# A change to a kernel

A Trainium2 kernel in Tile. Each change is traced through the code before it is run; then its result is given, and at the end why.

## The inputs

The reference program's inputs, by name, type and shape:

~~~text
x: float32 [4, 256, 256]
ctx_512: float32 [4, 64, 64]
g_xattn: float32 [4]
g_ffn: float32 [4]
L0_xattn_Wq: float32 [2048, 256]
L0_xattn_w_kc_q: float32 [16, 128, 192]
L0_xattn_w_kc_kv: float32 [16, 128, 64]
L0_xattn_W_qr: float32 [16, 192, 64]
L0_xattn_W_kr: float32 [16, 64, 64]
L0_xattn_Wo: float32 [256, 2048]
L0_ffn_gate_w: float32 [16, 256]
L0_ffn_gate_b: float32 [16]
L0_ffn_w1: float32 [16, 176, 256]
L0_ffn_b1: float32 [16, 176]
L0_ffn_w2: float32 [16, 256, 176]
L0_ffn_b2: float32 [16, 256]
L0_ffn_w3: float32 [16, 176, 256]
L0_ffn_b3: float32 [16, 176]
L0_ffn_ws1: float32 [352, 256]
L0_ffn_bs1: float32 [352]
L0_ffn_ws2: float32 [256, 352]
L0_ffn_bs2: float32 [256]
L0_ffn_ws3: float32 [352, 256]
L0_ffn_bs3: float32 [352]
L1_xattn_Wq: float32 [2048, 256]
L1_xattn_w_kc_q: float32 [16, 128, 192]
L1_xattn_w_kc_kv: float32 [16, 128, 64]
L1_xattn_W_qr: float32 [16, 192, 64]
L1_xattn_W_kr: float32 [16, 64, 64]
L1_xattn_Wo: float32 [256, 2048]
L1_ffn_w1: float32 [1024, 256]
L1_ffn_b1: float32 [1024]
L1_ffn_w2: float32 [256, 1024]
L1_ffn_b2: float32 [256]
L2_xattn_Wq: float32 [256, 256]
L2_xattn_Wkv_expand: float32 [512, 64]
L2_xattn_Wout: float32 [256, 256]
L2_ffn_weight: float32 [256, 256]
L2_ffn_bias: float32 [256]
L3_xattn_Wq: float32 [256, 256]
L3_xattn_Wkv_expand: float32 [512, 64]
L3_xattn_Wout: float32 [256, 256]
L3_ffn_gate_w: float32 [256, 8]
L3_ffn_w_gate_up: float32 [8, 256, 1024]
L3_ffn_w_down: float32 [8, 512, 256]
L3_ffn_shared_gate_up: float32 [256, 1024]
L3_ffn_shared_down: float32 [512, 256]
~~~

## The kernel

This version passes the check below. Parts that the changes do not touch are left out, as marked.

~~~python
from contextlib import ExitStack, nullcontext
from itertools import chain, zip_longest
import numpy as np
import concourse.bass as bass
import concourse.tile as tile
from concourse import mybir
from concourse.masks import make_identity
from concourse._compat import with_exitstack
F32 = mybir.dt.float32
BF16 = mybir.dt.bfloat16
F16 = mybir.dt.float16
I32 = mybir.dt.int32
U32 = mybir.dt.uint32
AF = mybir.ActivationFunctionType
ALU = mybir.AluOpType
AX = mybir.AxisListType
P = 128
B, S, D = 4, 256, 256
T = B * S
NT = T // P
TH = 512
NG = T // TH
TPG = TH // P
L, DC = 64, 64
NH, DK, CQ, CQH, R = 16, 128, 192, 96, 64
NP = NH // 2
NQ = NH // 4
EPS = 1e-5
NEG = -1e30
LOWEST = -3e38
TAKEN = 3e38
ROUND = 12582912.0
# ... lines 33 to 35 left out
HS = 2 * F0
HS0 = [(f, min(P, HS - f)) for f in range(0, HS, P)]
K0 = 6
E3, F3 = 8, 512
K3 = 2
def _blocks(experts, keep, dense=0):
    rows = T * keep * (experts - dense) // experts
    return (rows + (experts - dense) * (P - 1)) // P
DENSE0 = 5
NB0, NB3 = _blocks(E0, K0, DENSE0), _blocks(E3, K3)
SURE0, SURE3 = 17, 20
PLACED = 100
LEAD = 6
W0U = 2 * FU0 + 4
W0D = 2 * D
W0, W3 = W0U + W0D, 4 * F3 + 4 * D
BIG = E3 * W3
X0W = E0 * W0
S13 = 11 * W0
HALF = 16384
EARLY3 = 4
HIDDEN = EARLY3 * W3
C_SLOTS = 3
AHEAD = 5
AT_ONCE = 400
PIECE = 512
PARTS0 = (0, P), (P, P), (2 * P, 64 + FR0)
FIXED = 2 * DC + 8 + 2 * E0 + E0 + 8 + 2 * E3 + 4 + NB0 + 8 + 2 * NT + L + 1 + 2 * len(HS0)
FIXED16 = P + NB0 + P + E0 * E0
@with_exitstack
def tile_flamingo(ctx: ExitStack, tc: tile.TileContext, a: dict, out: bass.AP):
    nc = tc.nc
    const = ctx.enter_context(tc.tile_pool(name="const", bufs=1))
    sb = ctx.enter_context(tc.tile_pool(name="sb", bufs=2))
    dram = ctx.enter_context(tc.tile_pool(name="dram", bufs=1, space=bass.MemoryType.DRAM))
    psum = ctx.enter_context(tc.tile_pool(name="psum", bufs=2, space=bass.MemoryType.PSUM))
    def ps_mm():
        return psum.tile([P, 512], F32, tag="mm", name="mm", bufs=4)
    def ps_wide():
        return psum.tile([P, 2, 512], F32, tag="wide", name="wide", bufs=2)
    def t4(shape, name, dtype=F32):
        return sb.tile(shape, dtype, tag="t4", name=name, bufs=6)
    def region(tag, cols, name):
        return sb.tile([P, cols], F32, tag=tag, name=name, bufs=1)
    class Carver:
        def __init__(self, *regions):
            self.left = list(regions)
        def __call__(self, shape, dtype=F32):
            n = int(np.prod(shape[1:]))
            words = n if dtype in (F32, I32) else (n + 1) // 2
            i = next(i for i, r in enumerate(self.left) if r.shape[1] >= words)
            cut = self.left[i][: shape[0], :words]
# ... lines 88 to 93 left out
                return cut.rearrange("p (a b c) -> p a b c", a=shape[1], b=shape[2])
            return cut
    def small(shape, name, bufs=3, dtype=F32):
        return sb.tile(shape, dtype, tag=name, name=name, bufs=bufs)
    def behind(later, sooner):
        tc.add_manual_dep(
            later.ins,
            sooner.ins.name,
            mybir.DependencyInfo(mybir.DependencyClass.NoSync, mybir.DependencyReason.DATA),
            reason="not sooner",
        )
    def side_by_side(products):
        last = None
        for product in products:
            with tc.high_priority(AT_ONCE) if last else nullcontext():
                made = product()
            if last:
                behind(made, last)
            last = made
        return last
    kept: dict = {}
    copies = [0]
    busy = [False]
    def evacuate(dst, src):
        copies[0] += 1
        if copies[0] % 2 or busy[0]:
            nc.scalar.copy(dst, src)
        else:
            kept["copied"] = nc.vector.tensor_copy(dst, src)
    stream = const.tile([P, NT, D], F32, tag="x", name="x")
    x = [stream[:, t, :] for t in range(NT)]
    big = const.tile([P, BIG], F32, tag="big", name="big")
    def load_x(t, engine):
        engine.dma_start(out=x[t], in_=a["x"][t * P : (t + 1) * P, :])
    for t in range(TPG):
        load_x(t, nc.scalar if t % 2 else nc.sync)
    ident = const.tile([P, P], F32, tag="ident", name="ident")
    make_identity(nc, ident)
    ones = const.tile([P, P], F32, tag="ones", name="ones")
    nc.gpsimd.memset(ones, 1.0)
    eps = const.tile([P, 1], F32, tag="eps", name="eps")
    nc.gpsimd.memset(eps, EPS)
    root = small([P, 1], "root", 1)
    nc.scalar.activation(root, eps, AF.Sqrt)
    fixed = const.tile([P, FIXED], F32, tag="fixed", name="fixed")
    fixed16 = const.tile([P, FIXED16], F16, tag="fixed16", name="fixed16")
    left, left16 = [fixed], [fixed16]
    def take(n, pieces=left):
        cut, pieces[0] = pieces[0][:, :n], pieces[0][:, n:]
        return cut
    ropek = take(2 * DC).rearrange("p (k d) -> p k d", k=2)
    gates = take(8)
    gate0 = take(2 * E0).rearrange("p (c e) -> p c e", c=2)
    gate0_b = take(E0)
    b1_1 = take(8)
    gate3 = take(2 * E3).rearrange("p (c e) -> p c e", c=2)
    which = take(4)
    block = take(NB0)
    full = take(8)
    number0, number3 = take(NT), take(NT)
    causal = take(L)
    spare = take(1)
    shared_b = take(2 * len(HS0)).rearrange("p (k f) -> p k f", k=2)
    place = take(P, left16)
    block16 = take(NB0, left16)
    before = take(P, left16)
    upto = take(E0 * E0, left16).rearrange("p (e f) -> p e f", e=E0)
    ones16 = const.tile([P, P], F16, tag="ones16", name="ones16")
    causal16 = const.tile([P, L], BF16, tag="causal16", name="causal16")
    ident16 = const.tile([P, P], BF16, tag="ident16", name="ident16")
    bd_k = const.tile([P, B, P], F32, tag="bd_k", name="bd_k")
    ctxT = const.tile([DC, B, 2, L], F32, tag="ctxT", name="ctxT")
    tg = const.tile([P, 8], F32, tag="tg", name="tg")
    def move(dst, src):
        return lambda: nc.sync.dma_start(out=dst, in_=src)
    def whole(src, parts=P):
        def pieces(w):
            n = src.shape[1]
            step = PIECE if paced[0] else n
            return [move(w[:parts, i : min(i + step, n)], src[:, i : min(i + step, n)]) for i in range(0, n, step)]
        return pieces
    def halves(src, n):
        def pieces(w):
            return [
                move(
                    w[:, : n * src.shape[1]].rearrange("p (c f) -> p c f", c=n),
                    src.rearrange("(c p) f -> p c f", p=P),
                )
            ]
        return pieces
    def head_attention(layer, quant):
        def pieces(w):
            made = whole(a[f"L{layer}_q_out"])(w)
            made.append(move(w[:DC, 1024:1536], a[f"L{layer}_kv"]))
            if quant:
                made.append(
                    move(
                        w[:, 1536:2048].rearrange("p (c d) -> p c d", c=2),
                        a["L2_weight"].rearrange("(c p) d -> p c d", p=P),
                    )
                )
            return made
# ... lines 196 to 207 left out
    at = [0, 0]
    def issue(upto=C_SLOTS):
        while at[0] < len(loads) and at[0] - at[1] < upto:
            name, pieces = loads[at[0]]
            w = sb.tile([P, 2048], F32, tag="C", name=f"w_{name}", bufs=C_SLOTS)
            waiting.extend((name, piece) for piece in pieces(w))
            loaded[name] = w
            at[0] += 1
        if not paced[0]:
            forward(len(waiting))
    def apart(load, after):
        tc.add_manual_dep(
            load.ins,
            after.ins.name,
            mybir.DependencyInfo(mybir.DependencyClass.Sync, mybir.DependencyReason.DATA),
            reason="not beside the loads ahead of it",
        )
    def forward(n, after=None):
        for _ in range(min(n, len(waiting))):
            load = waiting.pop(0)[1]()
            if after is not None:
                apart(load, after)
    def ready(name):
        while any(name == of for of, _ in waiting):
            forward(1)
        return loaded[name]
    def used(name):
        del loaded[name]
        at[1] += 1
        issue()
    def load_experts0(lo, hi):
        w = big[:, lo * W0 : hi * W0].rearrange("p (e n) -> p e n", n=W0)
        for name, at, n in (("w13", 0, W0U), ("w2", W0U, W0D)):
            nc.sync.dma_start(
                out=w[:, :, at : at + n],
                in_=a[f"L0_{name}"][:, lo * n : hi * n].rearrange("p (e n) -> p e n", n=n),
            )
    def load_experts3(lo, hi, after=None):
        for e in range(lo, hi):
            w = big[:, e * W3 : (e + 1) * W3]
            for name, at, n in (("w_gate_up", 0, 2), ("w_down", 4 * F3, 4)):
                src = a[f"L3_{name}"][e]
                ld = nc.sync.dma_start(
                    out=w[:, at : at + n * src.shape[1]].rearrange("p (c f) -> p c f", c=n),
                    in_=src.rearrange("(c p) f -> p c f", p=P),
                )
                if after is not None:
                    apart(ld, after)
    w_att = big[:, :HALF]
    weff0 = w_att[:, :6144].rearrange("p (c q k n) -> p c q k n", c=2, q=NQ, k=6)
    w_kv0, w_o0, w_rk0 = w_att[:, 6144:7168], w_att[:, 7168:11264], w_att[:, 11264:13312]
# ... lines 259 to 271 left out
    context = sb.tile([P, 512], F32, tag="low", name="context", bufs=1)
    ctx2, kvr = (context[:, i * B * DC : (i + 1) * B * DC].rearrange("p (b d) -> p b d", b=B) for i in range(2))
    nc.sync.dma_start(out=ctx2.rearrange("p b d -> p (b d)"), in_=a["ctx"])
    def prepare():
        work = t4([P, 1024], "work")
        bd_v = work[:, : B * P].rearrange("p (b l) -> p b l", b=B)
        rot = work[:, B * P : B * (P + DC)].rearrange("p (b d) -> p b d", b=B)
        nc.gpsimd.memset(bd_v, 0.0)
        hd = DC // 2
        cos_k = ropek[:, 0:1, :].to_broadcast([P, B, DC])
        nc.vector.tensor_tensor(kvr, ctx2, cos_k, ALU.mult)
        for lo, hi in ((0, hd), (hd, 0)):
            sin_k = ropek[:, 1:2, lo : lo + hd].to_broadcast([P, B, hd])
            nc.vector.tensor_tensor(rot[:, :, lo : lo + hd], ctx2[:, :, hi : hi + hd], sin_k, ALU.mult)
        nc.vector.tensor_tensor(kvr, kvr, rot, ALU.add)
# ... lines 287 to 294 left out
        nc.scalar.copy(bd_k.rearrange("p b l -> p (b l)"), ps)
        yield
        ps = ps_mm()
        for b in range(B):
            nc.tensor.transpose(ps[:DC, b * P : (b + 1) * P], ctx2[:, b, :], ident)
        nc.scalar.copy(ctxT.rearrange("d b j l -> d (b j l)"), ps[:DC, :])
        yield
        nc.vector.tensor_copy(causal16, causal)
        nc.vector.tensor_copy(ident16, ident)
        nc.vector.memset(ones16, 1.0)
        yield
        yield
        yield
        yield
        yield
        yield
        zeros = t4([P, 1024], "zeros")
        nc.gpsimd.memset(zeros, 0.0)
        for sums in sums0:
            for half in range(2):
                zeroed(sums[half * TH : (half + 1) * TH], zeros)
        for sums in sums0:
            zeroed(sums[T:], zeros)
        yield
    sums0 = [dram.tile([T + P, D], F32, tag="sums0", name="sums0")]
    def zeroed(rows, zeros):
        nc.sync.dma_start(out=rows.rearrange("(p r) d -> p (r d)", p=P), in_=zeros[:, : rows.shape[0] * D // P])
    def tiled(rows, layer):
        order = "(p t) d -> p t d" if layer == 0 else "(t p) d -> p t d"
        return rows[:T].rearrange(order, t=NT)
    def keep_rows(sums, layer):
        for t in range(NT):
            nc.sync.dma_start(out=tiled(sums, layer)[:, t, :], in_=x[t])
    def layernorm(g, scalar=False, after=()):
        mv = small([P, TPG, 2], "mv")
        for i in range(TPG):
            st = small([P, 6], "st")
            made = nc.vector.bn_stats(st, x[g * TPG + i])
            if after:
                behind(made, after[0])
            nc.vector.bn_aggr(mv[:, i, :], st)
        rstd = small([P, TPG], "rstd")
        made = nc.scalar.activation(rstd, mv[:, :, 1], AF.Sqrt, bias=eps)
        if after:
            behind(made, after[1])
        nc.vector.reciprocal(rstd, rstd)
        xn = []
        if scalar:
            shift = small([P, TPG], "shift")
            nc.vector.scalar_tensor_tensor(shift, mv[:, :, 0], -1.0, rstd, ALU.mult, ALU.mult)
        for i in range(TPG):
            n = sb.tile([P, D], F32, tag="xn", name="xn", bufs=AHEAD + 2)
            if scalar:
                nc.scalar.activation(n, x[g * TPG + i], AF.Identity, bias=shift[:, i : i + 1], scale=rstd[:, i : i + 1])
                xn.append(n)
                continue
            kept["normal"] = nc.vector.tensor_scalar(
                n, x[g * TPG + i], mv[:, i, 0:1], rstd[:, i : i + 1], ALU.subtract, ALU.mult
            )
            xn.append(n)
        return xn
    def transposed(tiles, dtype=F32):
        xT = sb.tile([P, 2, TH], dtype, tag="xT", name="xT", bufs=2)
        for c in range(2):
            ps = ps_mm()
            for i, n in enumerate(tiles):
                nc.tensor.transpose(ps[:, i * P : (i + 1) * P], n[:, c * P : (c + 1) * P], ident)
            evacuate(xT[:, c, :], ps)
        return xT
    def normalised():
        out = []
        for g in range(NG):
            xn = layernorm(g)
            out.append((transposed(xn), xn))
        return out
    def mm2(ps, w, xT):
        for c in range(2):
            nc.tensor.matmul(ps, w(c), xT[:, c, :], start=(c == 0), stop=(c == 1))
    def exponentials(e, src):
        groups, n = e.shape[1], e.shape[2]
        mx = sb.tile([P, 16], F32, tag="mx", name="mx", bufs=3)[:, :groups]
        nc.vector.tensor_reduce(mx, src, AX.X, ALU.max)
        nc.vector.tensor_tensor(e, src, mx.unsqueeze(2).to_broadcast([P, groups, n]), ALU.subtract)
        nc.scalar.activation(e, e, AF.Exp)
    def weights(e):
        groups, n = e.shape[1], e.shape[2]
        sm = sb.tile([P, 16], F32, tag="sm", name="sm", bufs=3)[:, :groups]
        nc.vector.tensor_reduce(sm, e, AX.X, ALU.add)
        nc.vector.reciprocal(sm, sm)
        nc.gpsimd.tensor_tensor(e, e, sm.unsqueeze(2).to_broadcast([P, groups, n]), ALU.mult)
    def softmax_inplace(e, src):
        exponentials(e, src)
        weights(e)
    def transposed_pairs(e):
        aT = t4([P, NP, P], "attnT")
        ev = e.rearrange("p h l -> p (h l)")
        for half in range(2):
            ps = ps_mm()
            for i in range(4):
                pr = half * 4 + i
                nc.tensor.transpose(ps[:, i * P : (i + 1) * P], ev[:, pr * P : (pr + 1) * P], ident)
            nc.scalar.copy(aT[:, half * 4 : half * 4 + 4, :].rearrange("p i t -> p (i t)"), ps)
        return aT
    def gated_add(t, ps, gate):
        return nc.vector.scalar_tensor_tensor(x[t], ps, gate, x[t], ALU.mult, ALU.add)
    def in_flight(scores, attend, gate, beside=iter(())):
        made, outs = {}, {}
        for i in range(NT + 3):
            next(beside, None)
            if i < NT:
                made[i] = scores(i)
            if i >= 3:
                gated_add(i - 3, outs.pop(i - 3)[:, :D], gate)
            if 1 <= i <= NT:
                weights(made[i - 1])
            if 2 <= i < NT + 2:
                outs[i - 2] = attend(i - 2, made.pop(i - 2))
    def paired(steps):
        for _ in steps:
            next(steps, None)
            yield
    def in_turn(n, first, second):
        pending = None
        for i in range(n):
            made = first(i)
            if pending is not None:
                second(i - 1, pending)
            pending = made
        second(n - 1, pending)
# ... lines 424 to 472 left out
    def fold_queries0(f):
# ... lines 474 to 476 left out
        for c in range(2):
            for up in range(2):
# ... lines 479 to 496 left out
                )
        used(f"L0_qk{f}")
    def fold_output(w_kv, parts):
        wvo = sb.tile([P, NP, D], F32, tag="wvo", name="wvo", bufs=1)
        kv = w_kv.rearrange("k (h d) -> k h d", h=NH)
        h0 = 0
        for part in parts:
            w_o, n, done = part()
            wo = w_o.rearrange("k (h o) -> k h o", h=n)
            for h in range(h0, h0 + n, 4):
# ... lines 507 to 517 left out
                if h == h0 + n - 4:
                    done()
                yield
            h0 += n
        return wvo
    def at_once(steps):
        while True:
            try:
                next(steps)
            except StopIteration as end:
                return end.value
    def streamed(name, cols, n):
        return [
            lambda i=i: (ready(f"{name}{i}")[:, :cols], n, lambda: used(f"{name}{i}")) for i in range(2)
        ]
    def latents():
        t = big[:, HALF:].rearrange("p (g r t) -> p g r t", g=NG, r=NP)
        return [t[:, g] for g in range(NG)]
# ... lines 536 to 554 left out
        def scores(t):
            if t % 2 == 0:
                values(t // 2)
            ps = ps_wide()
            products(ps, t)
            e = t4([P, NH, L], "attn")
            exponentials(e, ps.rearrange("p a (h l) -> p (a h) l", l=L))
            return e
        def attend(t, e):
            aT, vo = transposed_pairs(e), vos[t // 2]
            ps = ps_mm()
            for s in range(NP):
                nc.tensor.matmul(ps[:, :D], aT[:, s, :], vo[:, s, :], start=(s == 0), stop=(s == NP - 1))
            return ps
        in_flight(scores, attend, gate, beside)
    def attention0(gate):
        xT = [transposed(layernorm(0))]
        fold_queries0(0)
        after = kept["copied"], kept["folded"]
# ... lines 574 to 636 left out
        def finished(f, g):
            for up, ps in enumerate(sums.pop((f, g))):
                last.append(nc.scalar.copy(qcT[g][:, 2 * f + up, :], ps))
# ... lines 640 to 664 left out
        tc.add_manual_dep(
# ... lines 666 to 672 left out
        s2 = kept["s2"] = sb.tile([P, 768], F32, tag="hits", name="s2", bufs=1)
# ... lines 674 to 677 left out
        def products(ps, t):
            g, i = divmod(t, TPG)
            for pr in range(NP):
                q, a_ = divmod(pr, 2)
                nc.tensor.matmul(
                    ps[:, q // 2, q % 2 * 256 : (q % 2 + 1) * 256].rearrange("p (j a l) -> p j a l", j=2, a=2)[:, :, a_, :],
                    qcT[g][:, pr, i * P : (i + 1) * P],
                    bd_k[:, t // 2, :],
                    start=True,
                    stop=True,
                )
# ... lines 689 to 730 left out
                def part(i, j):
                    h = 4 * c + 2 * i + j
                    return nc.tensor.matmul(
                        ps[j * DC : (j + 1) * DC, i * D : (i + 1) * D],
                        folded[:, h8 * NP + h, :],
                        w_q[:, h, :],
                        start=True,
                        stop=True,
                    )
# ... lines 740 to 749 left out
        made = big[:, HALF:].rearrange("p (b c n) -> p b c n", b=B, c=2)
        for pr in pairs:
            pss = [ps_mm() for _ in range(2)]
            def part(c, j):
                rows = slice(j * DC, (j + 1) * DC)
                return nc.tensor.matmul(
                    pss[j][:, c * D : (c + 1) * D],
                    weff[rows, pr, c * P : (c + 1) * P],
                    bd_k[rows, :, j * L : (j + 1) * L],
                    start=True,
                    stop=True,
                )
# ... lines 762 to 774 left out
        def queries(g):
            xn = layernorm(g)
            yield
            xTs.append(transposed(xn))
            yield
        first = queries(0)
        next(first)
        keyed, last = with_keys(weff, range(NP - 3))
# ... lines 783 to 785 left out
        def direct(ps, t):
            g, i = divmod(t, TPG)
            for c in range(2):
                for a in range(2):
                    nc.tensor.matmul(
                        ps[:, a, :],
                        xTs[g][:, c, i * P : (i + 1) * P],
                        keyed[:, t // 2, c, a * 512 : (a + 1) * 512],
                        start=(c == 0),
                        stop=(c == 1),
                    )
# ... lines 797 to 810 left out
        for half in range(2):
# ... lines 812 to 839 left out
    def attention23(layer, gate, beside):
# ... lines 841 to 845 left out
        def queries(g):
            xn = layernorm(g, layer == 3)
            yield
            xT = transposed(xn)
            yield
            pss = [ps_mm() for _ in range(2)]
            for half, ps in enumerate(pss):
                mm2(ps, lambda c: w_q[:, c, half * P : (half + 1) * P], xT)
            for half, ps in enumerate(pss):
                nc.scalar.mul(xT[:, half, :], ps, 0.25)
            qT.append(xT)
        for _ in queries(0):
            pass
        def scores(t):
# ... lines 860 to 862 left out
            if masked:
                for a in range(2):
# ... lines 865 to 870 left out
                    )
            def part(half, a):
                rows = slice(a * L, (a + 1) * L)
                return nc.tensor.matmul(
                    ps[:, a, half * D : (half + 1) * D],
                    qT[g][rows, half, i * P : (i + 1) * P],
                    kbd[rows, half, t // 2].rearrange("p i l -> p (i l)"),
                    start=not masked,
                    stop=(half == 1 or not masked),
                )
# ... lines 881 to 897 left out
        def attend(t, e):
# ... lines 899 to 910 left out
            cT = sb.tile([P, 2 * P], F32, tag="xn", name="ctxTok", bufs=AHEAD + 2)
# ... lines 912 to 921 left out
    def beside2(keys):
        for i in range(NT + 3):
            if i == NT + 1:
                kept["rounded"] = rounded(0)
            next(keys, None)
            yield
    def keyed(layer, gate):
        beside = iter(())
        if layer == 2:
            values = region("wqk", 2048, "values")
            for _ in keys_values(2, region("weff", 2048, "kbd2"), values[:, :1024]):
                pass
            beside = beside2(keys_values(3, region("wvo", 2048, "kbd3"), values[:, 1024:]))
        attention23(layer, gate, beside)
        for _ in beside:
            pass
    def chosen(xT, w, n, keep, bias, gate, cut):
        lg = ps_mm()
        for t in range(NT):
# ... lines 941 to 980 left out
    def most_chosen(counts, n, stride, gated, cut, keeping):
# ... lines 982 to 1008 left out
        return dense, weighed
    def placed(mask, n, keep, nb, stride, number, cut, keeping, gated=None):
        repeated = t4([P, 1024], "repeated")
        places16 = repeated[:, :512].bitcast(F16).rearrange("p (q t) -> p q t", t=NT)
# ... lines 1013 to 1026 left out
        nc.tensor.matmul(pos_ps, before, m16, start=True, stop=False)
        for j in range(1, NT + 1):
            nc.tensor.matmul(pos_ps[:, j:, :], ones16, m16[:, : NT + 1 - j, :], start=False, stop=(j == NT))
        step, at = 1, 0
# ... lines 1031 to 1065 left out
        nc.vector.scalar_tensor_tensor(
            place_of, first.unsqueeze(1).to_broadcast([P, NT, n]), float(P), pos[:, :NT, :], ALU.mult, ALU.add
        )
        yield
# ... lines 1070 to 1084 left out
        yield
        if gated is not None:
            kept["most chosen"] = weighed()
        hit = [cut([P, P, NT], F16) for _ in range(2)]
        val = [cut([P, nb, NT], F16) for _ in range(2)]
        ps = ps_mm()
        src = ps[:, :nb]
        for k in range(keep):
            h, v = hit[k % 2], val[k % 2]
            nc.vector.tensor_tensor(h, places16, off16[:, k : k + 1, :].to_broadcast([P, P, NT]), ALU.is_equal)
            nc.vector.tensor_tensor(v, blocks16, blk16[:, k : k + 1, :].to_broadcast([P, nb, NT]), ALU.is_equal)
            nc.vector.tensor_tensor(v, v, number16.unsqueeze(1).to_broadcast([P, nb, NT]), ALU.mult)
            for t in range(NT):
                nc.tensor.matmul(
# ... lines 1099 to 1104 left out
            yield
        none = cut([P, nb])
        scatter = keeping([P, nb], I32)
        gather = keeping([P, nb], I32)
        nc.vector.tensor_scalar(none, src, 0.0, spare, ALU.is_equal, ALU.mult)
        nc.vector.scalar_tensor_tensor(scatter, src, -1.0, none, ALU.add, ALU.add)
        listed = nc.vector.tensor_scalar(gather, scatter, T - 1, None, ALU.bitwise_and)
        passed = own.rearrange("p k m -> p (k m)").bitcast(F16)[:, : nb * n].rearrange("p (b e) -> p b e", e=n)
        expert = keeping([P, nb])
        offset = keeping([1, nb], I32)
        over = nc.vector.tensor_tensor(
            passed,
            block[:, :nb].unsqueeze(2).to_broadcast([P, nb, n]),
            ends.unsqueeze(1).to_broadcast([P, nb, n]),
            ALU.is_ge,
        )
# ... lines 1121 to 1125 left out
    def stored(normal, layer, n):
        xd = dram.tile([T, D + n], F32, tag=f"xd{layer}", name=f"xd{layer}")
        for g, xn in enumerate(normal):
            for i, n in enumerate(xn):
                t = g * TPG + i
                nc.sync.dma_start(out=tiled(xd, layer)[:, t, :D], in_=n)
        return xd
    def with_weights(xd, layer, gated):
        nc.sync.dma_start(out=tiled(xd, layer)[:, :, D:], in_=gated)
    class Experts:
        def __init__(self, route, xd, n, nb, stride, width, sums, w, hidden, between, ring=None):
            self.gather, self.scatter, self.expert, self.offset, self.used = route
            self.xd, self.experts, self.nb, self.stride = xd, n, nb, stride
            self.width = width
            self.sums, self.w, self.hidden = sums, w, hidden
            self.between = between
            self.ring = ring if ring is not None else [sb.tile([P, 4, D], F32, tag="xT", name="ring", bufs=2) for _ in range(2)]
            self.weight: dict = {}
# ... lines 1144 to 1149 left out
        def fetch(self, b):
            tag, bufs = ("xn", AHEAD + 2) if b < self.sure else ("low", 1)
            xs = sb.tile([P, 272 if b < self.sure else 512], F32, tag=tag, name="xs", bufs=bufs)[:, : D + self.experts]
            nc.gpsimd.indirect_dma_start(
                out=xs,
                out_offset=None,
                in_=self.xd,
                in_offset=bass.IndirectOffsetOnAxis(ap=self.gather[:, b : b + 1].bitcast(U32), axis=0),
            )
            self.xs[b] = xs
        def bring(self, first, after=None):
            n = min(8, self.sure - first)
            if n > 0:
                self.near[first // 8] = small([1, 8], "near", 2, I32)
                made = nc.vector.tensor_copy(self.near[first // 8][:, :n], self.offset[0:1, first : first + n])
                if after is not None:
                    behind(made, after)
        def offset_of(self, b, engine):
            offset = self.near[b // 8][:, b % 8 : b % 8 + 1] if b < self.sure else self.offset[0:1, b : b + 1]
            return engine.value_load(
                offset, min_val=0, max_val=self.stride * (self.w.shape[1] // self.stride - 1)
            )
        def copy(self, b):
            w = self.still[b] = sb.tile([P, 4 * self.width], F32, tag="C", name="still", bufs=C_SLOTS)
            n = 2 * self.width
            for c, (engine, copied) in enumerate(((nc.scalar, nc.scalar.copy), (nc.vector, nc.vector.tensor_copy))):
                copied(w[:, c * n : (c + 1) * n], self.w[:, bass.ds(self.offset_of(b, engine) + c * n, n)])
            self.st[b] = t4([P, 1024], "blk")
        def turn(self, b):
            st = self.st[b]
            ps = ps_mm()
            for c in range(2):
                turned = nc.tensor.transpose(ps[:, c * P : (c + 1) * P], self.xs[b][:, c * P : (c + 1) * P], ident)
                if b == 0 and self.after is not None:
                    behind(turned, kept["down"])
            copied = nc.vector.tensor_copy(st[:, :D], ps[:, :D])
            if b < self.sure and b % 8 == 4:
                self.bring(b + 4, copied)
            n = self.experts
            own = small([P, E0], "own")
            self.weight[b] = small([P, 1], "weight", 4)
            made = nc.vector.scalar_tensor_tensor(
                own[:, :n],
                block[:, :n],
                self.expert[:, b : b + 1],
                self.xs.pop(b)[:, D:],
                ALU.is_equal,
                ALU.mult,
                accum_out=self.weight[b],
            )
            if self.after is not None:
                behind(made, self.after)
            self.at[b] = self.offset_of(b, nc.tensor)
        def up(self, b, after=None):
# ... lines 1204 to 1206 left out
            for k in range(2):
                for f in range(0, n, P):
                    for c in range(2):
# ... lines 1210 to 1213 left out
                            st[:, c * P : (c + 1) * P],
                            start=(c == 0),
                            stop=(c == 1),
                        )
                        if after is not None:
                            behind(made, after)
            hT = self.hidden(b)
            nc.scalar.activation(hT, ps[:, 0, :], AF.Silu)
            nc.vector.tensor_tensor(hT, ps[:, 1, :], hT, ALU.mult)
        def down(self, b, after=None):
            hT, r = self.hidden(b), self.at.pop(b) + 4 * self.width
            ps = ps_mm()
            n = self.width // P
            for j in range(n):
                made = nc.tensor.matmul(
                    ps[:, :D],
                    hT[:, j * P : (j + 1) * P],
                    self.w[:, bass.ds(r + j * D, D)],
                    start=(j == 0),
                    stop=(j == n - 1),
                )
            y, w = self.ring[b // 4 % 2][:, b % 4, :], self.weight.pop(b)
            if b % 2:
                nc.vector.tensor_scalar(y, ps[:, :D], w, None, ALU.mult)
            else:
                nc.scalar.mul(y, ps[:, :D], w)
            self.away(b, y)
            return made
        def away(self, b, y):
            nc.gpsimd.indirect_dma_start(
                out=self.sums[b % len(self.sums)],
                out_offset=bass.IndirectOffsetOnAxis(ap=self.scatter[:, b : b + 1].bitcast(U32), axis=0),
                in_=y,
                in_offset=None,
                compute_op=ALU.add,
                **({} if self.sums[0].shape[0] > T else {"bounds_check": T - 1, "oob_is_err": False}),
            )
        def run(self, sure, lead=None):
            self.sure = sure
            for b in range(AHEAD):
                self.fetch(b)
            self.bring(0)
            if lead is None:
                self.blocks(0, sure, self.between, AHEAD)
            else:
                self.after = lead()
            with tc.If(self.used > sure):
                self.blocks(sure, self.nb, lambda i: None, 0)
            if lead is not None:
                next(self.dense)
                self.blocks(0, sure, self.between, AHEAD)
        def blocks(self, first, last, between, ahead):
            for i in range(first, last + 2):
                if i + ahead < last:
                    self.fetch(i + ahead)
                for b in range(first if i == first else i + 1, min(i + 2, last)):
                    self.copy(b)
                if i < last:
                    self.turn(i)
                pieces = [(self.up, i - 1)] * (first < i <= last) + [(self.down, i - 2)] * (i >= first + 2)
                if i == last:
                    pieces.reverse()
                done = None
                for piece, b in pieces:
                    done = piece(b, done if i == last else None)
                between(i)
    class Experts0(Experts):
        def copy(self, b):
            st = self.st[b] = self.hidden["st"][:, b % 3, :]
            n = W0U // 2
            r = self.offset_of(b, nc.scalar)
            nc.scalar.copy(st[:, D : D + n], self.w[:, bass.ds(r, n)])
            r = self.offset_of(b, nc.vector)
            nc.vector.tensor_copy(st[:, D + n : D + 2 * n], self.w[:, bass.ds(r + n, n)])
        def parts(self, b):
            hT = self.hidden["h"][:, b % 3]
            return hT[:, 0, :], hT[:, 1, :]
        def up(self, b, after=None):
            st = self.st.pop(b)
            w, ps = st[:, D : D + W0U], ps_mm()
            for f, n in PARTS0:
                for c in range(2):
                    nc.tensor.matmul(
                        ps[:n, f : f + P],
                        w[:, c * FU0 + f : c * FU0 + f + n],
                        st[:, c * P : (c + 1) * P],
                        start=(c == 0),
                        stop=(c == 1),
                    )
            gate, lin, both = (ps[:, f : f + P] for f, _ in PARTS0)
            most, rest = self.parts(b)
            self.weighted = first_part(most, gate, lin, w)
            second_part(rest, both, w)
        def down(self, b, after=None):
            ps = ps_mm()
            most, rest = self.parts(b)
            down_parts(ps[:, :D], most, rest, self.w, self.at.pop(b))
            y, w = self.ring[:, b % 3, :], self.weight.pop(b)
            if b % 2:
                nc.vector.tensor_scalar(y, ps[:, :D], w, None, ALU.mult)
            else:
                nc.scalar.mul(y, ps[:, :D], w)
            self.away(b, y)
    def first_part(most, gate, lin, w):
        bias = w[:, 2 * FU0 :]
        nc.scalar.activation(most, gate, AF.Silu, bias=bias[:, 0:1])
        return nc.vector.scalar_tensor_tensor(most, lin, bias[:, 1:2], most, ALU.add, ALU.mult)
    def second_part(rest, both, w):
        bias = w[:, 2 * FU0 :]
        low, high = slice(FR0), slice(64, 64 + FR0)
        nc.scalar.activation(rest[low], both[high], AF.Silu, bias=bias[high, 2:3])
        return nc.vector.scalar_tensor_tensor(rest[low], both[low], bias[low, 2:3], rest[low], ALU.add, ALU.mult)
    def down_parts(ps, most, rest, w, at):
        nc.tensor.matmul(ps, most, w[:, bass.ds(at + W0U, D)], start=True, stop=False)
        return nc.tensor.matmul(ps, rest[:96], w[:96, bass.ds(at + W0U + D, D)], start=False, stop=True)
    def dense0(xT, w0, offset, wts, added):
        held: dict = {}
        def start(j):
            w = held[j] = t4([P, 1024], "dense")
            n = W0U // 2
            def at(engine):
                return engine.value_load(offset[0:1, j : j + 1], min_val=0, max_val=W0 * (E0 - 1))
            r = at(nc.scalar)
            nc.scalar.copy(w[:, :n], w0[:, bass.ds(r, n)])
            nc.vector.tensor_copy(w[:, n : 2 * n], w0[:, bass.ds(at(nc.vector) + n, n)])
            held[j, "at"] = at(nc.tensor)
        def products(ps, w, f, n, g):
            mm2(ps, lambda c: w[:, c * FU0 + f : c * FU0 + f + n], xT[g])
        def most(j, g):
            if g == 0 and j == 0:
                start(0)
            w, ps = held[j], ps_wide()
            h = held[j, g] = t4([P, 2, TH], "h")
            nc.gpsimd.memset(h[:, 1, :], 1.0)
            for k in range(2):
                products(ps[:, k, :], w, k * P, P, g)
            kept["dense"] = first_part(h[:, 0, :], ps[:, 0, :], ps[:, 1, :], w)
        def rest(j, g):
            w, ps = held[j], ps_wide()
            f, n = PARTS0[2]
            products(ps[:n, 0, :], w, f, n, g)
            second_part(held[j, g][:, 1, :], ps[:, 0, :], w)
            if g and j + 1 < DENSE0:
                start(j + 1)
        def down(j, g):
            w, h, ps = held[j], held.pop((j, g)), ps_wide()
            flat = ps.rearrange("p a (b d) -> p (a b) d", d=D)
            for i in range(TPG):
                its = slice(i * P, (i + 1) * P)
                kept["down"] = down_parts(flat[:, i, :], h[:, 0, its], h[:, 1, its], w0, held[j, "at"])
            for i in range(TPG):
                gated_add(g * TPG + i, flat[:, i, :], wts[:, j, g * TPG + i : g * TPG + i + 1])
            if j == DENSE0 - 1:
                added(g)
        units = [(j, g) for j in range(DENSE0) for g in range(NG)]
        for i in range(len(units) + 1):
            for k, piece in ((0, most), (1, down), (0, rest)):
                if 0 <= i - k < len(units):
                    piece(*units[i - k])
                    yield
    def in_three(n, first, second, third):
        for i in range(n + 2):
            for k, f in enumerate((first, second, third)):
                if 0 <= i - k < n:
                    f(i - k)
    def ffn0(gate):
        normal = normalised()
        xT = [xt for xt, _ in normal]
        xd = stored([xn for _, xn in normal], 0, E0)
        work, places = big[:, X0W : BIG - 400], Carver(big[:, BIG - 400 :])
        cut = Carver(work, region("weff", 2048, "scratch0"))
        route: list = []
        def routing():
            gated, mask = yield from chosen(xT, gate0, E0, K0, gate0_b, gate, cut)
            with_weights(xd, 0, gated)
            route.append((yield from placed(mask, E0, K0, NB0, W0, number0, cut, places, gated)))
        steps = routing()
        next(steps)
        s13 = big[:, S13 : S13 + 4 * HS].rearrange("p (k c n) -> p k c n", k=2, c=2)
        s2 = kept.pop("s2").rearrange("p (f o) -> p f o", f=len(HS0))
        held: dict = {}
        def up(g, f):
            at, n = HS0[f]
            ps = ps_wide()
            for k in range(2):
                mm2(ps[:n, k, :], lambda c: s13[:, k, c, at : at + n], xT[g])
            if f % 2 == 0:
                held[g, f // 2] = t4([P, 2, TH], "shared")
            h = held[g, f // 2][:, f % 2, :]
            nc.scalar.activation(h[:n], ps[:n, 0, :], AF.Silu, bias=shared_b[:n, 0, f : f + 1])
            nc.vector.scalar_tensor_tensor(h[:n], ps[:n, 1, :], shared_b[:n, 1, f : f + 1], h[:n], ALU.add, ALU.mult)
            if f == len(HS0) - 1:
                nc.gpsimd.memset(h[n : n + 1], 1.0)
        def down(t):
            g, i = divmod(t, TPG)
# ... lines 1409 to 1421 left out
            y = sb.tile([P, D], F32, tag="xn", name="y", bufs=AHEAD + 2)
            nc.scalar.mul(y, ps[:, :D], gate)
            nc.gpsimd.tensor_tensor(x[t], x[t], y, ALU.add)
        units = [(up, 0, f) for f in range(3)] + [(up, 1, 0)]
        for t in range(TPG):
            units += [(down, t)] + ([(up, 1, t + 1)] if t < 2 else [])
        units += [(down, t) for t in range(TPG, NT)]
        for i, (unit, *of) in enumerate(units):
            unit(*of)
            if i > 2:
                next(steps, None)
            if unit is up and of == [1, 2]:
                load_experts0(11, 13)
            next(steps, None)
        for _ in steps:
            pass
        placing = route[0]
        lay = Carver(work)
        hidden = {"st": lay([P, 3, D + W0U]), "h": lay([P, 3, 2, P])}
        ring = sb.tile([P, 768], F32, tag="hits", name="ring0", bufs=1).rearrange("p (i d) -> p i d", i=3)
# ... lines 1442 to 1446 left out
        def collect():
            for g in range(NG):
                m = t4([P, TPG, D], "more")
                nc.sync.dma_start(out=m, in_=tiled(sums0[0], 0)[:, g * TPG : (g + 1) * TPG, :])
                more.append(m)
        def added(g):
            for t in range(0, TPG, 2):
                two = stream[:, g * TPG + t : g * TPG + t + 2, :]
                nc.vector.tensor_tensor(two, two, more[g][:, t : t + 2, :], ALU.add)
        w0 = big[:, : E0 * W0]
        dense = dense0(xT, w0, *kept.pop("most chosen"), added)
        def lead():
            for _ in range(LEAD):
                next(dense)
            return kept["dense"]
        def between(i):
            if i % 2 and i < 16:
                next(fold)
            if i > 0:
                forward(3, moe.weighted)
            next(dense)
        moe = Experts0(placing, xd, E0, NB0, W0, F0, sums0, w0, hidden, between, ring)
        moe.dense = dense
        moe.run(SURE0, lead)
        collect()
        for _ in dense:
# ... lines 1473 to 1478 left out
    def ffn3(gate):
        normal = normalised()
        xT = [xt for xt, _ in normal]
        xd = stored([xn for _, xn in normal], 3, E3)
        cut = Carver(*(region(tag, 2048, "scratch3") for tag in ("weff", "wqk")))
        route: list = []
        def routing():
            gated, mask = yield from chosen(xT, gate3, E3, K3, None, gate, cut)
            with_weights(xd, 3, gated)
            route.append((yield from placed(mask, E3, K3, NB3, W3, number3, cut, cut)))
        steps = routing()
        next(steps)
        gu = loaded["L3_sgu"].rearrange("p (c k n) -> p c k n", c=2, k=2)
        dn = loaded["L3_sd"][:, :1024].rearrange("p (f o) -> p f o", f=4)
        held: dict = {}
        def up(g, f):
            ps = ps_wide()
            for k in range(2):
                mm2(ps[:, k, :], lambda c: gu[:, c, k, f * P : (f + 1) * P], xT[g])
            if f % 2 == 0:
                held[g, f // 2] = t4([P, 2, TH], "shared")
            h = held[g, f // 2][:, f % 2, :]
            nc.scalar.activation(h, ps[:, 0, :], AF.Silu)
            nc.vector.tensor_tensor(h, ps[:, 1, :], h, ALU.mult)
        def down(t):
            g, i = divmod(t, TPG)
            ps = ps_mm()
            for f in range(4):
                nc.tensor.matmul(
                    ps[:, :D],
                    held[g, f // 2][:, f % 2, i * P : (i + 1) * P],
                    dn[:, f, :],
                    start=(f == 0),
                    stop=(f == 3),
                )
            gated_add(t, ps[:, :D], gate)
        units = [(up, 0, f) for f in range(4)] + [(up, 1, 0)]
        for t in range(TPG):
            units += [(down, t)] + ([(up, 1, t + 1)] if t < 3 else [])
        units += [(down, t) for t in range(TPG, NT)]
        for unit, *of in units:
            unit(*of)
            next(steps, None)
        for _ in steps:
            pass
        used("L3_sgu")
        used("L3_sd")
        keep_rows(out, 3)
        hidden = region("wvo", 2048, "hidden3")
        def of(b):
            return hidden[:, (b % 4) * 512 : (b % 4 + 1) * 512]
        moe = Experts(route[0], xd, E3, NB3, W3, F3, [out], big, of, lambda i: None)
        moe.run(SURE3)
    def ternary(k):
        return loaded[f"L1_w{k}"][:, :1024].bitcast(BF16)
    def three_terms(terms, v, rest, scalar):
        nc.scalar.copy(terms[0], v)
        nc.vector.tensor_tensor(rest, v, terms[0], ALU.subtract)
        (nc.scalar.copy if scalar else nc.vector.tensor_copy)(terms[1], rest)
        nc.vector.tensor_tensor(terms[2], rest, terms[1], ALU.subtract)
    def ternary1():
        n = D * 1024
        sums = small([P, 2], "sums", 1)
        for k in range(2):
            part = small([P, 16], "part", 2)
            for i in range(4):
                done = nc.vector.tensor_reduce(
                    part[:, i * 4 : (i + 1) * 4],
                    loaded[f"L1_w{k + 1}"][:, i * 512 : (i + 1) * 512].rearrange("p (a b) -> p a b", a=4),
                    AX.X,
                    ALU.add,
                    apply_absolute_value=True,
                )
                behind(done, kept["normal"])
                yield
            nc.vector.tensor_reduce(sums[:, k : k + 1], part, AX.X, ALU.add)
        ps = ps_mm()
        nc.tensor.matmul(ps[:, :2], ones, sums, start=True, stop=True)
        thr = small([P, 2], "thr", 1)
        nthr = small([P, 2], "nthr", 1)
        nc.vector.tensor_scalar(thr, ps[:, :2], 1.0 / n, 0.7, ALU.mult, ALU.mult)
        nc.vector.tensor_scalar(nthr, thr, -1.0, None, ALU.mult)
        for k in range(2):
            for i in range(4):
                v = loaded[f"L1_w{k + 1}"][:, i * 512 : (i + 1) * 512]
                low = sb.tile([P, 512], F32, tag="low", name="low", bufs=1)
                nc.vector.tensor_scalar(low, v, nthr[:, k : k + 1], None, ALU.is_le)
                nc.vector.scalar_tensor_tensor(
                    ternary(k + 1)[:, i * 512 : (i + 1) * 512], v, thr[:, k : k + 1], low, ALU.is_ge, ALU.subtract
                )
                yield
    def ffn1(gate):
        b2_1 = sb.tile([P, 512], F32, tag="low", name="b2_1", bufs=1)[:, :D]
        nc.sync.dma_start(out=b2_1, in_=a["L1_b2"].partition_broadcast(P))
        w1 = ternary(1).rearrange("p (c f) -> p c f", c=2)
        w2 = ternary(2).rearrange("p (f o) -> p f o", f=8)
        hidden = big[:, HIDDEN:].bitcast(BF16).rearrange("p (g k f t) -> p g k f t", g=NG, k=3, f=8)
        def inputs(g):
            two = sb.tile([P, 2, 2, TH], BF16, tag="xT", name="xT", bufs=2)
# ... lines 1578 to 1591 left out
        def up(g):
            for f2 in range(4):
# ... lines 1594 to 1596 left out
                for j in range(2):
                    f = 2 * f2 + j
                    ps = ps_mm()
                    for k, term in enumerate(xT[g]):
                        for c in range(2):
# ... lines 1602 to 1607 left out
                            )
                    nc.scalar.activation(h[:, j, :], ps, AF.Gelu, bias=b1_1[:, f : f + 1])
                three_terms([hidden[:, g, k, 2 * f2 : 2 * f2 + 2, :] for k in range(3)], h, h, f2 % 2 == 1)
            return hidden[:, g]
        def down(g, terms):
            for i in range(TPG):
# ... lines 1614 to 1623 left out
                y = sb.tile([P, D], F32, tag="xn", name="y", bufs=AHEAD + 2)
                nc.vector.tensor_tensor(y, ps[:, :D], b2_1, ALU.add)
                gated_add(g * TPG + i, y, gate)
        in_turn(NG, up, down)
        used("L1_w1")
        used("L1_w2")
        load_experts3(EARLY3, E3)
    def quantised():
        w = loaded["L2"][:, 1536:2048].rearrange("p (c d) -> p c d", c=2)
# ... lines 1633 to 1636 left out
        nc.vector.tensor_scalar(ws, ws, 1e-8, 1.0 / 127.0, ALU.max, ALU.mult)
        nc.vector.reciprocal(inv, ws)
        for c in range(2):
            q = w[:, c, :]
# ... lines 1641 to 1645 left out
    def weights2(gate):
        q16, ws = kept.pop("quantised")
        kept_2 = sb.tile([P, 768], F32, tag="hits", name="kept_2", bufs=1)
        wqT = kept_2[:, :256].bitcast(BF16).rearrange("p (d o) -> p d o", d=2)
        scale, bias = kept_2[:, 256:512], kept_2[:, 512:]
        ps = ps_mm()
        flat = ps[:, :256].bitcast(BF16)
# ... lines 1653 to 1655 left out
        nc.scalar.copy(wqT.rearrange("p d o -> p (d o)"), flat)
        nc.sync.dma_start(out=bias, in_=a["L2_bias"].partition_broadcast(P))
        nc.gpsimd.tensor_scalar(bias, bias, gate, None, ALU.mult)
        nc.vector.tensor_scalar(ws, ws, gate, None, ALU.mult)
        spread = sb.tile([P, D], F32, tag="xn", name="spread", bufs=AHEAD + 2)
# ... lines 1661 to 1664 left out
        nc.scalar.copy(scale, ps[:, :D])
        return wqT, scale, bias
    def rounded(g):
        bias = kept["weights2"][2]
        xn = layernorm(g, True)
        xs = small([P, TPG], "xs")
# ... lines 1671 to 1673 left out
        nc.vector.tensor_scalar(xs, xs, 1.0 / 127.0, 1e-12, ALU.mult, ALU.max)
        nc.vector.reciprocal(xi, xs)
        whole_numbers = []
        for i, n in enumerate(xn):
# ... lines 1678 to 1681 left out
        for i in range(TPG):
            t = g * TPG + i
            nc.gpsimd.tensor_tensor(x[t], x[t], bias, ALU.add)
        return whole_numbers, xs
    def ffn2(gate):
        used("L2")
        wqT, scale, _ = kept["weights2"]
        for g, (xq, xs) in enumerate([kept.pop("rounded"), rounded(1)]):
            xqT = sb.tile([P, 2, TH], BF16, tag="xT", name="xT", bufs=2)
# ... lines 1691 to 1695 left out
            for i in range(TPG):
# ... lines 1697 to 1702 left out
                y = sb.tile([P, D], F32, tag="xn", name="y", bufs=AHEAD + 2)
                nc.vector.scalar_tensor_tensor(y, ps[:, :D], xs[:, i : i + 1], scale, ALU.mult, ALU.mult)
                nc.gpsimd.tensor_tensor(x[t], x[t], y, ALU.add)
    steps = [
        attention0,
        ffn0,
        attention1,
        ffn1,
        lambda gate: keyed(2, gate),
        ffn2,
        lambda gate: keyed(3, gate),
        ffn3,
    ]
    for i, step in enumerate(steps):
        k = 4 * (i % 2) + i // 2
        if step is ffn1:
            kept["weights2"] = weights2(tg[:, 6:7])
        step(tg[:, k : k + 1])
def _rope(length, dim):
    f32 = np.float32
    inv = f32(1.0) / np.power(f32(10000.0), np.arange(0, dim, 2, dtype=f32) / f32(dim))
    f = np.arange(length, dtype=f32)[:, None] * inv[None, :].astype(f32)
    return np.repeat(np.sin(f), 2, axis=-1), np.repeat(np.cos(f), 2, axis=-1)
def _halves(w):
    return w.reshape(2, P, -1).transpose(1, 0, 2).reshape(P, -1)
def _layout(i):
    a = {
        "x": i["x"].reshape(T, D),
        "ctx": np.tile(i["ctx_512"].transpose(1, 0, 2).reshape(L, -1), (2, 1)),
# ... lines 1732 to 1735 left out
    a["ropeq"] = np.stack([np.tile(ropeq[:64], (2, 1, 1, 1)), np.tile(ropeq[64:], (4, 1, 1, 1))], axis=1)
# ... lines 1737 to 1739 left out
    ropek = np.tile(np.stack([cos, sin], axis=1), (2, 1, 1))
# ... lines 1741 to 1774 left out
    bias = np.stack([b1[:P], b3[:P], both, np.zeros_like(both)], axis=2)
# ... lines 1776 to 1797 left out
def _fixed(i, ropek):
# ... lines 1799 to 1822 left out
    def beside(parts, dtype):
        parts = [p.reshape(P, -1) if p.ndim > 1 else np.tile(p, (P, 1)) for p in parts]
        return np.concatenate(parts, axis=1).astype(dtype)
    return beside(wide, np.float32), beside(narrow, np.float16)
def kernel(**inputs):
# ... lines 1828 to 1832 left out
    aps = {
        k[3:]: nc.dram_tensor(k, v.shape, mybir.dt.from_np(v.dtype), kind="ExternalInput").ap()
        for k, v in arrays.items()
    }
    out = nc.dram_tensor("out_dram", (T, D), F32, kind="ExternalOutput").ap()
# ... lines 1838 to 1842 left out
~~~

## The check

Each version is built for the chip and then run in the instruction-level simulator with its race detector on. The run must end, and the outputs must be finite and agree with the reference within bounds. A version can fail by a data race, a semaphore race, a deadlock, NaN or inf, wrong values, a read of memory that it has not written, or a refusal by the build. The simulator fills memory that was never written with NaN and refuses most reads of bytes that still belong to an earlier tile. Tile gives a tile its slot at its first write; tiles of one tag take their slots in the order in which the code first writes them, while other ready work may be reordered; a deadlock over slots is found when the kernel is built.

## Change 1, to the kernel above

~~~diff
--- before.py
+++ after.py
@@ -1253,15 +1253,14 @@
             for b in range(AHEAD):
                 self.fetch(b)
             self.bring(0)
-            if lead is None:
-                self.blocks(0, sure, self.between, AHEAD)
-            else:
+            if lead is not None:
                 self.after = lead()
-            with tc.If(self.used > sure):
-                self.blocks(sure, self.nb, lambda i: None, 0)
-            if lead is not None:
+                self.general()
                 next(self.dense)
-                self.blocks(0, sure, self.between, AHEAD)
+            self.blocks(0, sure, self.between, AHEAD)
+        def general(self):
+            with tc.If(self.used > self.sure):
+                self.blocks(self.sure, self.nb, lambda i: None, 0)
         def blocks(self, first, last, between, ahead):
             for i in range(first, last + 2):
                 if i + ahead < last:
@@ -1271,11 +1270,11 @@
                 if i < last:
                     self.turn(i)
                 pieces = [(self.up, i - 1)] * (first < i <= last) + [(self.down, i - 2)] * (i >= first + 2)
-                if i == last:
+                if i == last == self.sure:
                     pieces.reverse()
                 done = None
                 for piece, b in pieces:
-                    done = piece(b, done if i == last else None)
+                    done = piece(b, done if i == last == self.sure else None)
                 between(i)
     class Experts0(Experts):
         def copy(self, b):
@@ -1527,7 +1526,10 @@
         hidden = region("wvo", 2048, "hidden3")
         def of(b):
             return hidden[:, (b % 4) * 512 : (b % 4 + 1) * 512]
-        moe = Experts(route[0], xd, E3, NB3, W3, F3, [out], big, of, lambda i: None)
+        def between(i):
+            if i == SURE3 // 2:
+                moe.general()
+        moe = Experts(route[0], xd, E3, NB3, W3, F3, [out], big, of, between)
         moe.run(SURE3)
     def ternary(k):
         return loaded[f"L1_w{k}"][:, :1024].bitcast(BF16)
~~~

### Trace

1. The diff, hunk by hunk.
 - `run`: the `lead is None` path loses its trailing `tc.If`. The other path keeps `lead()`, the conditional blocks, `next(self.dense)`, main blocks. The `If` moves into `general()`, which reads `self.used`, `self.sure`, `self.nb`.
 - `blocks`: the reversal and the `done` chaining now apply only when `i == last == self.sure`.
 - `ffn3`: `between(10)` calls `moe.general()`. This touches tags C (3 slots), t4 (6), weight (4), own (3), low (1), the PSUM tags mm and wide, `hidden`, the ring and `out`.

2. ffn0 order. Before: `lead()`, If, `next(self.dense)`, blocks(0, 17). After: `self.after = lead()`, `self.general()`, `next(self.dense)`, `self.blocks(0, sure, ...)`. The sequence is the same. `self.sure = sure` is the first line of `run`, so `general()` has it. No main block is in flight there, since only fetches, `bring(0)` and `lead()` precede it.

3. Reversal. The main call has last = sure, so its reversal stays. In the conditional call last = nb. For ffn3, `_blocks(8, 2)` gives (2048 + 1016) // 128 = 23, and 23 != 20. At i = 23 the order becomes `up(22)`, `down(21)`, then `down(22)` at i = 24. Hidden slots 22 % 4 = 2 and 21 % 4 = 1 differ. For Experts0, neighbouring blocks differ modulo 3. Each `down` still follows its own `up`, and only scheduling edges are lost.

4. Names in ffn3. `between` reads `moe` only when `run` calls it, after the assignment. i = 10 occurs once in range(0, 22). The nested call passes `lambda i: None`, so there is no recursion. `self.after` is read by the passing `turn` too, and its setting in `__init__` is left out.

5. State at `between(10)`. Trip 10 does `fetch(15)`, `copy(11)`, `turn(10)`, `up(9)`, `down(8)`. Still pending are `down(9)` and all of `up(10)` onwards. Live are still[10], still[11], st[10], weight[9], weight[10], at[9], at[10], hidden slot 9 % 4 = 1, and xs[11] to xs[15].

6. Does tag C deadlock? The nested trip i = 20 has `range(20, 22)`, so it copies 20 and 21. With 10 and 11 live, that asks for four tiles in three slots. still[20] can take block 9's slot after `up(9)`, traced before the If. still[21] must wait for still[20], whose release needs `up(20)`. `up(20)` needs `turn(20)` and `copy(20)`, neither of which needs still[21]. A first write that lacks a slot does not stop other ready work from being ordered ahead, and slots come from a free pool, not by rotation. So 20, 21 and 22 can pass through one slot. All three users are inside the same If, so nothing outside has to be interleaved. The lines of `up` that fetch still (1204 to 1206) are left out; the main loop, which fits three slots, requires its release there.

7. Tag weight, four slots. At nested trip 22, 9, 10, 20 and 21 are live and `turn(22)` wants a fifth. weight[20] is freed by `nc.scalar.mul(y, ps[:, :D], w)` in `down(20)`, which depends on `up(20)` and not on the write of weight[22] in `turn(22)`. Reordering resolves this as well. t4: st[10], 20, 21 and 22 are at most four of six; st[11] gets its slot at its write in `turn(11)`, after the If.

8. Other tags. Blocks 20 to 22 fetch into "low" with one slot, freed by each `turn`. They do not take "xn", so the five prefetched tiles stay intact. PSUM tiles of `up(9)` and `down(8)` have their readers traced before the If. `near` is untouched, since `b < self.sure` is false; offsets come from `self.offset`.

9. Ring. Blocks 20 to 22 use `self.ring[1]`, indices 0 to 2, last used by 4 to 6. The write waits for those scatter DMAs. The next users, 12 to 14, wait in turn. The indirect adds into `out` keep tracked ordering; their sum order changes only in rounding.

10. Is `hidden` safe? `of(b)` gives slot b % 4. `up(20)` writes slot 0, whose block 8 was consumed by `down(8)` in trip 10. `up(21)` writes slot 21 % 4 = 1, columns 512 to 1023. Block 9's activations are there, and `down(9)` is traced at i = 11, after the If. Tile keeps program order on the region: write 9, write 21, read by `down(9)`. If the branch runs, `down(9)` multiplies block 21's hidden values with block 9's weights. That is finite and wrong, and it is not a race. `up(22)` writes slot 2, which `up(10)` rewrites later, so it is harmless.

11. When does the branch run? Only under `self.used > 20`. There are 2048 choices over eight experts: 16 full blocks plus partial ones, so between 16 and 23. The routing of the check's inputs is not printed. SURE3 = 20 of 23 and SURE0 = 17 look like constants matched to the measured block counts, with the If kept for other inputs. If the count is at most 20, the body is skipped and slot 1 still holds block 9.

12. Skipped branch. Main blocks 0 to 19 run in full with the same reversed tail at i = 20. `self.used` is loaded before either position. Values at[9] and at[10] stay held in tensor-engine registers across the If; only a few more are live inside, and the printed lines show no limit being reached. Waits around the If are Tile's own.

13. Weighing. ffn0 is unchanged apart from the order of `up` and `down` in one trip of the conditional blocks. In ffn3 the added slot demand in steps 6 and 7 resolves by reordering. The one definite fault is data-dependent: `hidden` slot 1 is overwritten when more than 20 blocks are used, giving wrong values. A slot deadlock at build is a smaller risk. The riskiest access is `up(21)` writing `hidden[:, 512:1024]`, kept from running by `tc.If(self.used > self.sure)` when the count fits 20. The forecast is a narrow pass, with wrong values as the main alternative.

Verdict before the run: it passes the check (chance of passing: 60 in 100).

### Result

The version deadlocked.

~~~text
DeadlockException: Deadlock detected!
Tile xs_8422 (needed by I-8425, InstDMACopy from kernel.py::1153) is waiting for a slot of tag 'xn' of pool 'sb' (bufs=7); all of that tag's slots are held by xs_7719, xs_7789, xs_7859, xs_7929, xs_7999, xs_8280, xs_8350.
Tile still_8074 (needed by I-8069, BassTileConditionalBlock from kernel.py::1262) is waiting for a slot of tag 'C' of pool 'sb' (bufs=3); only 2 of that tag's slots are held (by still_7933, still_8003), but this control-flow block can't start until as many are free as its body uses.
If the tiles on a line above must be live at the same time, raise bufs= for their tag or give some of them another tag.
  line 1840, in kernel: with tile.TileContext(nc) as tc:
~~~

## Trying a fix

The C line says the conditional block cannot start: `still_7933` and `still_8003`, the copies of blocks 10 and 11, leave one of three slots. The body uses three: trip 20 copies 20 and 21, and trip 21 copies 22. Block 10's copy is held until `up(10)`, traced after the If and writing the `hidden` slot that `up(22)` writes, so it waits for the If. The `xn` line follows: stalled turns leave seven rows held and `xs_8422` waiting. The line at fault is `moe.general()` inside `between`. Weight is short too: 9 and 10 hold two of four, and the body needs three. `up(21)` also overwrites block 9's activations before `down(9)`. Draining the main blocks before a midway If cures all three; more C slots would leave the last.

~~~diff
--- before.py
+++ after.py
@@ -1254,9 +1254,14 @@
                 self.fetch(b)
             self.bring(0)
+            first = 0
             if lead is not None:
                 self.after = lead()
                 self.general()
                 next(self.dense)
-            self.blocks(0, sure, self.between, AHEAD)
+            else:
+                first = sure // 2
+                self.blocks(0, first, self.between, AHEAD)
+                self.general()
+            self.blocks(first, sure, self.between, AHEAD)
         def general(self):
             with tc.If(self.used > self.sure):
@@ -1264,5 +1269,5 @@
         def blocks(self, first, last, between, ahead):
             for i in range(first, last + 2):
-                if i + ahead < last:
+                if i < last and i + ahead < max(last, self.sure):
                     self.fetch(i + ahead)
                 for b in range(first if i == first else i + 1, min(i + 2, last)):
@@ -1527,8 +1532,5 @@
         def of(b):
             return hidden[:, (b % 4) * 512 : (b % 4 + 1) * 512]
-        def between(i):
-            if i == SURE3 // 2:
-                moe.general()
-        moe = Experts(route[0], xd, E3, NB3, W3, F3, [out], big, of, between)
+        moe = Experts(route[0], xd, E3, NB3, W3, F3, [out], big, of, lambda i: None)
         moe.run(SURE3)
     def ternary(k):
~~~

Blocks 0 to 9 finish `up` and `down` before the If, so C, weight and `hidden` carry nothing across it, and tag order keeps copies 10 and 11 behind 20 to 22. The fetch bound brings rows 10 to 14 in the first half and 15 to 19 in the second, each once; five of seven `xn` slots stay held, and the body takes `low`. The split's boundary is the new risk, but the expert call in `ffn0` already carries prefetched rows across an If. A pass is likely. Chance of passing: 86 in 100.

The patched version passed the check.

The shared `hidden` slot is not what holds block 10's copy. That slot orders only the `activation` and the multiply of `up(10)`, while the copy is read by its matmuls. These wait because they first write a PSUM tile of tag `wide`, and the body's `up` calls write tiles of that tag earlier in the code. Lines 1204 to 1206 of `up` are left out, so this is read from `ps[:, 0, :]` and `ps[:, 1, :]`. The turns from block 11 on wait in the same way over tag `mm`.

The pass confirms that no slot shortage is left with the pipeline drained before block 10. It does not prove the `weight` shortage, which the message does not list, or the `hidden` overwrite, and the patched version was not run on a chip. The patch cures the fault for the check. The midway If stays; the overlap of blocks 8 and 9 with 10 goes. More C and `weight` slots plus separate `hidden` columns could keep it, if they fit.

## Why change 1 failed

The message gives the deciding rule: the block "can't start until as many are free as its body uses". A tile that the body does not use, and whose last use is traced after the If and waits for it, can never make up that number. Before the change, `ffn3` traced the If after all main blocks, and `ffn0` before any of them, so no main block's C, `weight` or `hidden` data was live across it.

On a chip. The build stops while the instructions are being ordered, so no program exists and nothing reaches a chip.

The trace in hindsight. Step 6 went wrong: "So 20, 21 and 22 can pass through one slot." It treated the body's tiles as if each could wait for its own slot after the If had begun. Tile schedules an If as one discrete unit, so its slots must be free at entry. Step 5 had listed still[10] and still[11] as live; setting them against the body's copies would have shown the stall.

Step 7 repeats the assumption for `weight`. The message does not list that tag, so its effect is not shown.

The overwrite of slot 1 that step 10 found is a real second fault when the branch runs, though no run reached it. The patched version lacks it, since `down(9)` is traced before the If. Step 13 ranked the deadlock too low.

To carry over. When a `tc.If` is moved into the middle of a software pipeline, count for each tag the tiles still live at that point whose last use comes after the block and must wait for it, for instance because it first writes a tile of a tag that the body also writes. Then, for a tag whose slots can hold all the tiles that the body uses, compare the free slots with those of them that hold no slot yet. Do not assume that reordering inside the body can make up a shortage at its entry.
